# A change to a kernel

A Trainium2 kernel in raw Bass. Each change is traced through the code before it is run; then its result is given, and at the end why.

## The inputs

The reference program's inputs, by name, type and shape:

~~~text
L0_attn_x: float32 [1, 2048, 128]
L0_attn_W_in: float32 [2564, 128]
L0_attn_dw_weight: float32 [256, 4]
L0_attn_dw_bias: float32 [256]
L0_attn_W_out: float32 [128, 256]
L0_attn_skip: float32 [256]
L0_attn_dt_bias: float32 [4]
L0_attn_theta_raw: float32 [4, 128]
L0_attn_k_raw: float32 [4, 128]
L0_ffn_router_w: float32 [128, 8]
L0_ffn_router_b: float32 [8]
L0_ffn_sw1: float32 [128, 256]
L0_ffn_sb1: float32 [256]
L0_ffn_sw2: float32 [256, 128]
L0_ffn_sb2: float32 [128]
L0_ffn_rw1: float32 [8, 128, 256]
L0_ffn_rb1: float32 [8, 256]
L0_ffn_rw2: float32 [8, 256, 128]
L0_ffn_rb2: float32 [8, 128]
~~~

## The kernel

This version passes the check below. Parts that the changes do not touch are left out, as marked.

~~~python
from contextlib import ExitStack
import concourse.bass as bass
from concourse import mybir
F32 = mybir.dt.float32
ALU = mybir.AluOpType
ACT = mybir.ActivationFunctionType
AX = mybir.AxisListType
T, DM = 2048, 128
NH, HD, NS = 4, 64, 128
DI = NH * HD
TAPS = 4
NE, NX, HF = 8, 9, 256
TS = 128
GT = 4
NT, NG = T // TS, T // (TS * GT)
KP = GT * NH
GC = GT * TS
SL = TS + 1
MID = TS // 2
PC = KP * SL
DT_MIN, DT_MAX = 1e-4, 0.1
E_MAX = 0.11
PI = 3.141592653589793
K_MAX = 0.5
EPS_LN, EPS_L2 = 1e-5, 1e-8
HALO = TAPS - 1
COL_Z, COL_U, COL_DT, COL_BC = 0, DI, 2 * DI, 2 * DI + NH
DS = MID // 2
EXPERT_SLOT, EXPERT_SLOTS = 8, 7
MAT_OPS = 20
ROUTER_STAGES = 8
STEP_OPS = 3 * DS
UNITS = tuple((g, 0, GT) for g in range(NG - 1)) + ((NG - 1, 0, GT // 2), (NG - 1, GT // 2, GT))
EARLY, LAST = NG - 1, NG
ST = 4 * KP * 2
CHUNK = 4
CHUNKS = DS // CHUNK
CONV_AFTER = ((0, 2), (1, 3), (2, 5), (3, 6), (4, 7), (5, 8), (6, 8), (7, 8))
POOL_FILLS = ((0, 8), (8, 8), (16, 8))
LAST_FILL = (24, 8)
FILL_OPS = 8
POOL_FILL_OPS = 8 * len(POOL_FILLS)
FREE_AFTER = (6, 7)
PRODUCTS, COPIES, SUMS, NORMS, NORMS_C, TAIL, TAIL_O, TAIL_T, OUT = 1, 2, 0, 2, 4, 4, 5, 6, 7
MASK, UBAR, GATES, TILE_OUT, STATE_SUM, STATE = 2, 3, 5, 6, 7, 3
MID_STEPS = KP + OUT + 1
A_STATS, A_XN, A_XNT = KP - 2, KP - 1, KP
STEPS_OF = (MID_STEPS,) * (NG - 1) + (KP + 1,)
END = NT - 1
TURNED = NH * END
L_U, L_Z = KP + 4, KP + 6
F_INV, F_BETA, F_DEN, F_ALPHA = KP + 2, KP + 3, KP + 3, KP + 5
(F_STATS, F_XN, F_XNT, F_LOGITS, F_EXP, F_LOG1P, F_ROWS, F_BCAST, F_LOG, F_SCAN, F_CENTRE) = (
    0, 2, 4, 5, 6, 7, 8, 9, 14, 16, 18)
F_LOG_HEADS = F_BCAST + 1
BCAST_AT, DEN_AT = (9, 10, 12, 13), (11, 12, 14, 14)
WARM = (22, 3, 15)
def due(g, k, lag):
    c, r = divmod(k - lag - (NH - 1), NH)
    return [GT * g + c] if r == 0 and 0 <= c < GT else []
def view(t, offset, *dims):
    full = t[:]
    return bass.AP(tensor=full.tensor, offset=full.offset + offset,
                   ap=[list(full.ap[0])] + [[s, n] for s, n in dims])
def build(nc, x, w_inT, dw_wT, dw_bT, w_outT, skipT_in, dt_bias, theta_rawT, k_rawT,
          router_w, router_b, sw1, sb1T, sw2, sb2, rw1, rb1T, rw2, rb2, out):
    ctx = ExitStack()
    with ctx:
        def sb(name, *shape, dtype=F32):
            return ctx.enter_context(nc.sbuf_tensor(name, list(shape), dtype))
        def sem(name):
            return ctx.enter_context(nc.semaphore(name))
# ... lines 73 to 89 left out
        before = sb("before", 128, NE, NE)
# ... lines 91 to 95 left out
        xr = [sb(f"xr{i}", 128, GT, DM) for i in range(3)]
        xn = sb("xn", 128, GT, DM)
# ... lines 98 to 100 left out
        rstd = sb("rstd", 128, GT)
        shift = sb("shift", 128, GT)
# ... lines 103 to 106 left out
        DTN = 1
# ... lines 108 to 121 left out
        NSQ = len(sq)
        mm = [sb(f"mm{i}", NS, 4, 2, TS) for i in range(2)]
        big = sb("big", 128, 16 * 2 * TS)
        part = lambda i: big[:, i * 2 * TS:(i + 1) * 2 * TS].rearrange("p (i t) -> p i t", i=2)
# ... lines 126 to 161 left out
        def bank(name):
            return ctx.enter_context(nc.psum_tensor(name, [128, 512], F32))
        BC = [bank("BC0"), bank("BC1")]
        GV = [bank("GV0"), bank("GV1")]
        G_COLS, V_COLS = slice(0, TS), slice(TS, 3 * TS)
        RR = bank("RR")
        OO = bank("OO")
        YY = [RR, OO]
        HB = [bank("HB0"), bank("HB1")]
# ... lines 171 to 178 left out
        ln_var, ln_rstd, ln_xn = sem("ln_var"), sem("ln_rstd"), sem("ln_xn")
        h_ready, h_free = sem("h_ready"), sem("h_free")
# ... lines 181 to 188 left out
        mat_d, step, conv, conv_up, fill, fill_p = (sem(s) for s in ("mat_d", "step", "conv", "conv_up", "fill", "fill_p"))
# ... lines 190 to 193 left out
        r_done, tail_done, rts_done, rt_done, z_done, y1_done, op_done, x2_done, xi_done = (sem(s) for s in
            ("r_done", "tail_done", "rts_done", "rt_done", "z_done", "y1_done", "op_done", "x2_done",
             "xi_done"))
# ... lines 197 to 199 left out
        def coef2(f, kind, second):
            slot = MID + 1 + second if f else MID - second
            return view(ab, kind * PC + slot, (SL, KP), (2 if f else -2, DS))
        c1 = lambda f, second: coef2(f, 1 - f, second)
        c2 = lambda f, second: coef2(f, f, second)
        def entry(f, row, operand):
            comp = lambda role: f if role == "x" else 1 - f
            return view(big, ((2 * f + comp(operand)) * 2 + comp(row)) * DS * KP, (DS, KP), (1, DS))
        scr = lambda f, i: view(mm[f], i * DS * KP, (DS, KP), (1, DS))
        scr_x = lambda f: view(hist, f * DS * KP, (DS, KP), (1, DS))
# ... lines 210 to 224 left out
        HC = GT * MID
# ... lines 226 to 231 left out
        LN1, LN2 = 0, 1
        def ln_index(kind, g):
            if kind == LN1:
                return max(2 * g - 1, 0)
            return 2 * g + 2 if g < NG - 1 else NG + g
        acc_before = lambda u, e: NX * (GT * UNITS[u][0] + UNITS[u][1]) + e * (UNITS[u][2] - UNITS[u][1])
        whole = lambda u: u < EARLY
        banks_of = lambda u: GV if u == EARLY else YY
        hh_of = lambda u, n: hh[n % 2] if whole(u) else hh_half[n % 2]
        USE = {}
        def plan(*name):
            USE[name] = len(USE)
        def plan_early(g, k):
            if k == F_XNT:
                plan("xnT", g)
            if k == F_LOGITS:
                plan("logits", g)
            if k == F_ROWS:
                plan("rows", g)
            if g and k in BCAST_AT:
                plan("bcast", g, BCAST_AT.index(k))
# ... lines 253 to 305 left out
            def dma_x(g):
                if g >= 3:
                    sp.wait_ge(st_out, 16 * (g - 2))
                sp.dma_start(xr[g % 3][:], xv[g]).then_inc(ld_x[g], 16)
# ... lines 310 to 339 left out
        LD_S, LD_U, LD_W, LD_F = 3 * 16, 2 * 16, 4 * 16, 11 * 16
        @block.tensor
        def _(pe):
            uses = [0]
            def h_bank(*name):
                n = USE[name]
                assert n == uses[0]
                uses[0] += 1
                if n >= 2:
                    pe.wait_ge(h_free, n - 1)
                return HB[n % 2]
            def norm_T(kind, g):
                pe.wait_ge(ln_xn, ln_index(kind, g) + 1)
                hb = h_bank("xnT" if kind == LN1 else "xnT2", g)
                for c in range(*(UNITS[g][1:] if kind == LN2 else (0, GT))):
                    last = pe.transpose(hb[:, c * TS:(c + 1) * TS], xn[:, c, :], ident[:])
                last.then_inc(h_ready, 1)
            def front_early(g, k):
                if k == F_XNT:
                    norm_T(LN1, g)
                if k == F_LOGITS:
                    pe.wait_ge(h_free, h_read_of("xnT", g))
                    hb = h_bank("logits", g)
                    for c in range(GT):
                        last = pe.matmul(hb[:, NH * c:NH * c + NH],
                                         xnTs[g % 2][:, HALO + c * TS:HALO + (c + 1) * TS],
                                         winT[:, COL_DT:COL_DT + NH], start=True, stop=True)
                    last.then_inc(h_ready, 1)
                if k == F_ROWS:
                    pe.wait_ge(dt_done, g + 1)
                    hb = h_bank("rows", g)
                    pe.transpose(hb[0:KP, 0:TS], dtts[g % 2][:], ident[:]).then_inc(h_ready, 1)
                heads_at = BCAST_AT if g else range(F_BCAST, F_BCAST + NH)
                if k in heads_at:
# ... lines 374 to 376 left out
                    for c in range(GT):
                        row = NH * c + h
                        last = pe.matmul(hb[:, c * TS:(c + 1) * TS], ident[0:KP, row:row + 1].broadcast_to([KP, 128]),
                                         dtr, start=True, stop=True)
                    last.then_inc(h_ready if g else first_dt, 1)
            def keep_busy(n):
                for _ in range(n):
                    pe.transpose(GV[1][:, G_COLS], ident[:], ident[:])
            def u_part(g, i, j, hb):
                o = i * 2 * TS
                for k in range(TAPS):
                    last = pe.matmul(hb[:, j * 2 * TS:(j + 1) * 2 * TS], taps[:, k, j * 128:(j + 1) * 128],
                                     xnTs[g % 2][:, o + k:o + k + 2 * TS], start=(k == 0), stop=(k == TAPS - 1))
                return last
            def front_late(g, what, i):
                if g == 0:
                    pe.wait_ge(taps_done, 1)
                xt = xnTs[g % 2]
                o = i * 2 * TS
                hb = h_bank(what, g, i)
                if what == "u":
                    for j in range(2):
                        last = u_part(g, i, j, hb)
                if what == "z":
                    for j in range(2):
                        last = pe.matmul(hb[:, j * 2 * TS:(j + 1) * 2 * TS],
                                         winT[:, COL_Z + j * 128:COL_Z + (j + 1) * 128],
                                         xt[:, HALO + o:HALO + o + 2 * TS], start=True, stop=True)
                if what == "us":
                    pe.wait_ge(h_free, h_read_of("u", g, i))
                    for c in range(2):
                        for j in range(2):
                            last = pe.transpose(hb[:, c * DI + j * 128:c * DI + (j + 1) * 128],
                                                uT[:, j, o + c * TS:o + (c + 1) * TS], ident[:])
                last.then_inc(h_ready, 1)
            def router(u):
                pe.wait_ge(h_free, h_read_of("xnT2", u))
                hb = h_bank("router", u)
                for c in range(*UNITS[u][1:]):
                    last = pe.matmul(hb[:, NE * c:NE * c + NE], xnT2[:, c * TS:(c + 1) * TS], rw[:],
                                     start=True, stop=True)
                last.then_inc(h_ready, 1)
            def router_T(u):
                pe.wait_ge(w9_done, u + 1)
                hb = h_bank("w9T", u)
                for c in range(*UNITS[u][1:]):
                    last = pe.transpose(hb[0:NX, c * TS:(c + 1) * TS], w9[:, c, :], ident[:])
                last.then_inc(h_ready, 1)
            def hidden(u, e):
                if whole(u):
                    for i in range(2):
                        hb = h_bank("hidden", u, e, i)
                        pe.matmul(hb[:], w1[:, e, i * 128:(i + 1) * 128], xnT2[:], start=True, stop=True)\
                            .then_inc(h_ready, 1)
                else:
                    hb = h_bank("hidden", u, e)
                    if e == 0:
                        pe.wait_ge(h_free, h_read_of("xnT2", u))
                    cols = slice(UNITS[u][1] * TS, UNITS[u][2] * TS)
                    for i in range(2):
                        last = pe.matmul(hb[:, i * 2 * TS:(i + 1) * 2 * TS], w1[:, e, i * 128:(i + 1) * 128],
                                         xnT2[:, cols], start=True, stop=True)
                    last.then_inc(h_ready, 1)
            def expert_out(u, e):
                pe.wait_ge(h_free, h_read_of("hidden", u, e, 1) if whole(u) else h_read_of("hidden", u, e))
                g, c0, c1 = UNITS[u]
                n = u * NX + e
                h = hh_of(u, n)
                if e >= 2:
                    pe.wait_ge(acc, acc_before(u, e - 1))
                elif u == EARLY:
                    pe.wait_ge(gm_done, NT * NH)
                    pe.wait_ge(vt_done, TURNED)
                yb = banks_of(u)[n % 2]
                for c in range(c0, c1):
                    to = slice((c - c0) * TS, (c - c0 + 1) * TS)
                    for i in range(2):
                        last = pe.matmul(yb[:, to], h[:, i, to], w2[:, e, i, :],
                                         start=(i == 0), stop=(i == 1 and e != NE))
                    if e == NE:
                        last = pe.matmul(yb[:, to], w9T[:, c * TS:(c + 1) * TS], b2[:], start=False, stop=True)
                last.then_inc(y_ready, 1)
            def proj(q):
                g, k = divmod(q, KP)
                c, h = divmod(k, NH)
                if q >= 2:
# ... lines 463 to 471 left out
            def sums(tile):
                q = NH * tile
                hb = h_bank("sums", tile)
                pe.wait_ge(sq_done, q + NH)
                for i in range(2):
                    for h in range(NH):
                        last = pe.matmul(hb[32 * h:32 * h + 1, 0:2 * TS], ones[:],
                                         sq[(q + h) % NSQ][:, 2 * i:2 * i + 2, :], start=(i == 0), stop=(i == 1))
                last.then_inc(h_ready, 1)
            def gv(q):
                v, w, b = vt[q % 2], wt[q % 8], GV[q % 2]
                pe.wait_ge(wv_done, q + 1)
                if q >= 2:
                    pe.wait_ge(gm_done, q - 1)
                    pe.wait_ge(vt_done, min(q - 1, TURNED))
                for i in range(2):
                    last = pe.matmul(b[:, G_COLS], v[:, i, :], w[:, i, :], start=(i == 0), stop=(i == 1))
                if q < TURNED:
                    for i in range(2):
                        last = pe.transpose(b[:, TS * (1 + i):TS * (2 + i)], v[:, i, :], ident[:])
                last.then_inc(gv_done, 1)
            def norms_back(tile):
                pe.wait_ge(h_free, h_read_of("sums", tile))
                hb = h_bank("norms", tile)
                for i in range(2):
                    last = pe.transpose(hb[:, i * TS:(i + 1) * TS], rrow[:, i, :], ident[:])
                last.then_inc(h_ready, 1)
            def norms_C(tile):
                pe.wait_ge(inv_done, tile + 1)
                hb = h_bank("normsC", tile)
                for h in range(NH):
                    last = pe.matmul(hb[h % 2 * HD:(h % 2 + 1) * HD, h // 2 * TS:(h // 2 + 1) * TS],
                                     rinv[:, 1, h:h + 1].broadcast_to([128, HD]), ident[:], start=True, stop=True)
                last.then_inc(h_ready, 1)
            head = lambda h: slice(h * HD, (h + 1) * HD)
            rows = lambda h: slice((h % 2) * HD, (h % 2 + 1) * HD)
            def tail_R(tile):
                pe.wait_ge(ub_done, tile + 1)
                pe.wait_ge(vt_done, min(NH * (tile + 1), TURNED))
                if tile:
                    pe.wait_ge(z_done, tile)
                    pe.wait_ge(acc, GT * NX * (tile // GT))
                for h in range(NH):
                    last = pe.matmul(RR[rows(h), (h // 2) * 2 * NS:(h // 2 + 1) * 2 * NS], ub[tile % 2][:, head(h)],
                                     vts[(NH * tile + h) % 8], start=True, stop=True)
                last.then_inc(r_done, 1)
            def tail_O(tile):
# ... lines 519 to 524 left out
                if tile:
                    pe.wait_ge(x2_done, tile)
                for h0 in range(0, NH, 2):
                    for j in range(3):
# ... lines 529 to 537 left out
            def tail_T(tile):
                pe.wait_ge(rts_done, tile + 1)
                for i in range(2):
                    for j in range(2):
                        last = pe.transpose(RR[:, i * DI + j * 128:i * DI + (j + 1) * 128], rts[:, j, i, :], ident[:])
                last.then_inc(rt_done, 1)
            def op(tile):
                g, c = divmod(tile, GT)
                pe.wait_ge(skip_done, g + 1)
                pe.wait_ge(y1_done, tile + 1)
                for i in range(2):
                    pe.matmul(OO[:, 2 * TS:2 * TS + DM], uT[:, i, c * TS:(c + 1) * TS], woT[:, i, :],
                              start=(i == 0), stop=False)
                for i in range(2):
                    last = pe.matmul(OO[:, 2 * TS:2 * TS + DM], y1[tile % 2][:, i, :], woT[:, i, :],
                                     start=False, stop=(i == 1))
                last.then_inc(op_done, 1)
# ... lines 555 to 648 left out
        def _(act):
            uses = [0]
            def h_read(*name):
                n = USE[name]
                assert n == uses[0]
                uses[0] += 1
                act.wait_ge(h_ready, n + 1)
                return HB[n % 2]
            by_tile = lambda t: t.rearrange("p (c t) -> p c t", c=GT)
            def front_early(g, k):
# ... lines 659 to 701 left out
                if g == 0 and 0 <= k - F_LOG_HEADS < NH:
                    h = k - F_LOG_HEADS
                    act.wait_ge(den_done, h + 1)
                    act.activation(logs_of(h), logs_of(h), ACT.Ln, bias=1.0).then_inc(ln_den, 1)
                if g and k == F_LOG:
                    act.wait_ge(den_done, NH * (g + 1))
                    act.activation(lden[:], lden[:], ACT.Ln, bias=1.0).then_inc(ln_den, 1)
            def head_powers():
                for h in range(NH):
                    act.wait_ge(lcum, h + 1)
                    act.activation(powers_of(PC, h), logs_of(h), ACT.Exp, scale=-1.0).then_inc(inv_den, 1)
                    act.activation(powers_of(0, h), logs_of(h), ACT.Exp).then_inc(de_done, 1)
            def inverse_den(g):
                act.wait_ge(lcum, NH + 2 * g)
                act.wait_ge(wv_done, KP * g)
                for f in range(2):
                    last = act.activation(powers_at(PC, f), logs_at(f), ACT.Exp, scale=-1.0)
                last.then_inc(inv_den, 1)
            def running_den(g):
                for f in range(2):
                    last = act.activation(powers_at(0, f), logs_at(f), ACT.Exp)
                last.then_inc(de_done, 1)
            def front_late(g, what, i):
                hb = h_read(what, g, i)
                tiles = slice(i * 2 * TS, (i + 1) * 2 * TS)
                by_half = lambda t: t[:].rearrange("p (j t) -> p j t", j=2)
                before = GT * (g - 1) + 2 * (i + 1)
                if what == "u":
                    if g:
                        act.wait_ge(op_done, before)
                    for j in range(2):
                        last = act.activation(uT[:, j, tiles], by_half(hb)[:, j, :], ACT.Silu, bias=biasu[:, j:j + 1])
                if what == "z":
                    if g:
                        act.wait_ge(gate_done, before)
                    last = act.activation(szT[:, :, tiles], by_half(hb), ACT.Silu)
                if what == "us":
                    if g:
                        act.wait_ge(ub_done, before)
                    last = act.activation(us[:, 2 * i:2 * i + 2, :], hb[:].rearrange("p (c d) -> p c d", c=2), ACT.Copy)
                last.then_inc(h_free, 1)
# ... lines 743 to 756 left out
            def pair(q):
                act.wait_ge(bc_ready, q + 1)
                if q and q % KP == 0:
                    act.wait_ge(y_ready, NX * (q // KP))
                b = BC[q % 2]
                if q >= NSQ:
                    act.wait_ge(h_ready, h_read_of("sums", (q - NSQ) // NH))
                if q % KP == 0:
                    act.wait_ge(conv, CHUNKS * (q // KP + 1))
                act.activation(sq[q % NSQ], b[:].rearrange("p (j t) -> p j t", j=4), ACT.Square).then_inc(sq_done, 1)
            def vt_copy(q):
                act.wait_ge(gv_done, q + 1)
                if q >= 8:
                    act.wait_ge(tail_done, (q - 8) // NH + 1)
                act.activation(vts[q % 8][:], GV[q % 2][:, V_COLS].rearrange("p (i n) -> p i n", i=2), ACT.Copy)\
                    .then_inc(vt_done, 1)
            def sums_copy(tile):
                hb = h_read("sums", tile)
                if tile:
                    act.wait_ge(h_free, h_read_of("norms", tile - 1))
                act.activation(rrow[:], hb[:, 0:2 * TS].rearrange("p (j t) -> p j t", j=2), ACT.Copy)\
                    .then_inc(h_free, 1)
            def norms_copy(tile):
                hb = h_read("norms", tile)
                if tile:
                    act.wait_ge(inv_done, tile)
                act.activation(nsq[:], view(hb, 0, (TS, 2), (32, NH)), ACT.Identity, bias=eps_l2[:]).then_inc(h_free, 1)
            def norms_C_copy(tile):
                hb = h_read("normsC", tile)
                if tile:
                    act.wait_ge(gate_done, tile)
                act.activation(rcb[:], hb[:, 0:2 * TS].rearrange("p (i t) -> p i t", i=2), ACT.Copy)\
                    .then_inc(h_free, 1)
            def rts_copy(tile):
                act.wait_ge(r_done, tile + 1)
                if tile:
                    act.wait_ge(rt_done, tile)
                act.activation(rts[:], RR[:].rearrange("p (j i n) -> p j i n", j=2, i=2), ACT.Copy)\
                    .then_inc(rts_done, 1)
            def norm2(u):
                hb = h_read("xnT2", u)
                g, c0, c1 = UNITS[u]
                if 0 < u < LAST:
                    act.wait_ge(y_ready, NX * u)
                act.activation(xnT2[:, c0 * TS:c1 * TS], hb[:, c0 * TS:c1 * TS], ACT.Copy).then_inc(h_free, 1)
            def router_read(u):
                hb = h_read("router", u)
                g, c0, c1 = UNITS[u]
                act.activation(lg[:, c0:c1], hb[:, c0 * NE:c1 * NE].rearrange("p (c e) -> p c e", e=NE), ACT.Copy)\
                    .then_inc(h_free, 1)
            def router_exp(u):
                g, c0, c1 = UNITS[u]
                act.wait_ge(lg_c, u + 1)
                act.activation(el[:, c0:c1], ls[:, c0:c1], ACT.Exp).then_inc(el_done, 1)
            def router_T(u):
                hb = h_read("w9T", u)
                cols = slice(UNITS[u][1] * TS, UNITS[u][2] * TS)
                act.activation(w9T[:, cols], hb[0:NX, cols], ACT.Copy).then_inc(h_free, 1)
            def gelus(u, e):
# ... lines 816 to 820 left out
                if whole(u):
                    act.activation(h[:, 0, :], hb[:], ACT.Gelu, bias=b1[:, e, 0:1]).then_inc(h_free, 1)
                    hb = h_read("hidden", u, e, 1)
                    act.activation(h[:, 1, :], hb[:], ACT.Gelu, bias=b1[:, e, 1:2]).then_inc(h_free, 1)
                else:
                    for i in range(2):
# ... lines 827 to 830 left out
            act.wait_ge(ld_s, LD_S)
            act.activation(sgt[:, 2 * NH:4 * NH], sgt[:, 0:2 * NH], ACT.Exp, scale=-1.0).then_inc(prep_a, 1)
            act.wait_ge(cst_g, 1)
            act.wait_ge(prep, 1)
# ... lines 835 to 843 left out
            for g in range(NG):
# ... lines 845 to 855 left out
                    for tile in due(g, k - 1, SUMS):
                        sums_copy(tile)
                    for tile in due(g, k - 1, TAIL):
                        rts_copy(tile)
                    if g + 1 < NG:
                        front_early(g + 1, k - 1)
                        if k - 1 == L_Z:
                            front_late(g + 1, "u", 0)
                            front_late(g + 1, "z", 0)
                        if k == F_INV:
                            inverse_den(g + 1)
                        if k == F_DEN:
                            running_den(g + 1)
                if g + 1 < NG:
                    front_late(g + 1, "us", 0)
                    front_late(g + 1, "u", 1)
                    front_late(g + 1, "z", 1)
                    norm2(g)
                    router_read(g)
                    front_late(g + 1, "us", 1)
                    for e in range(NX):
                        if e == NE:
                            router_T(g)
                        gelus(g, e)
                        if e == 0:
                            router_exp(g)
                        for n, last in CONV_AFTER:
                            if e == last:
                                convert(g + 1, n)
            norm2(EARLY)
            norms_copy(END)
# ... lines 887 to 905 left out
        def _(dve):
            chain = [0]
            def link(ins):
                chain[0] += 1
                ins.then_inc(dve_chain, 1)
                dve.wait_ge(dve_chain, chain[0])
            def norm_stats(kind, u):
                g, c0, c1 = UNITS[u] if kind == LN2 else (u, 0, GT)
                xg = xr[g % 3]
                if kind == LN1:
                    dve.wait_ge(ld_x[g], 16)
                if ln_index(kind, u):
                    dve.wait_ge(ln_xn, ln_index(kind, u))
                for c in range(GT) if kind == LN1 else (c1 - 1,):
                    last = dve.bn_stats(stats[:, c, :], xg[:, c, :])
                link(last)
                for c in range(c0, c1):
                    last = dve.bn_aggr(mv[:, c, :], stats[:, c, :])
                link(last)
                dve.tensor_scalar(mv[:, c0:c1, 1], mv[:, c0:c1, 1], EPS_LN, None, ALU.add).then_inc(ln_var, 1)
            def norm_apply(kind, u):
                g, c0, c1 = UNITS[u] if kind == LN2 else (u, 0, GT)
                xg = xr[g % 3]
                n = ln_index(kind, u)
                dve.wait_ge(ln_rstd, n + 1)
                if kind == LN2:
                    last = ("xnT", u + 1) if whole(u) else ("xnT2", u - 1)
                else:
                    last = ("xnT2", g - 2) if g >= 2 else ("xnT", g - 1)
                if n:
                    dve.wait_ge(h_ready, USE[last] + 1)
                for c in range(c0, c1):
                    last = dve.tensor_scalar(xn[:, c, :], xg[:, c, :], mv[:, c, 0:1], rstd[:, c:c + 1],
                                             ALU.subtract, ALU.mult)
                last.then_inc(ln_xn, 1)
            def front_early(g, k):
                if k == F_STATS:
# ... lines 943 to 971 left out
            def first_denominators(h):
                dve.wait_ge(first_id, h + 1)
                dve.tensor_tensor(den_of(h), view(DT0[h], 0, (TS, GT), (MID, 2), (1, MID)), den_of(h), ALU.mult)\
                    .then_inc(den_done, 1)
            def denominators(g, h):
                dve.wait_ge(h_free, h_read_of("bcast", g, h))
                dve.tensor_tensor(den_of(h), den_of(h), view(ab, DTN + h * SL, (NH * SL, GT), (MID, 2), (1, MID)),
                                  ALU.mult).then_inc(den_done, 1)
            def head_sums(h):
                dve.wait_ge(ln_den, h + 1)
                for f in range(2):
                    run = view(lden, NH * HC + h * HC if f else (h + 1) * HC - 1, (1 if f else -1, HC))
                    last = dve.tensor_tensor_scan(run, keep[:, 0:HC], run, 0.0, ALU.mult, ALU.add if f else ALU.subtract)
                last.then_inc(lcum, 1)
            def head_coefficients():
                head = lambda t, o: view(t, o, (NH * SL, GT), (1, TS))
                for h in range(NH):
                    dt = view(DT0[h], 0, (TS, GT), (1, TS))
                    dve.wait_ge(inv_den, h + 1)
                    dve.tensor_tensor(head(ab, PC + 1 + h * SL), dt, head(de, PC + 1 + h * SL), ALU.mult)\
                        .then_inc(beta_done, 1)
                    dve.wait_ge(de_done, h + 1)
                    last = dve.scalar_tensor_tensor(out=head(ab, h * SL + 1), in0=dt, scalar=avec[:, h:h + 1],
                                                    in1=head(de, h * SL), op0=ALU.mult, op1=ALU.mult)
                last.then_inc(ab_done, 1)
            def beta(g):
                dve.wait_ge(inv_den, NH + g)
                dve.tensor_tensor(view(ab, PC + 1, (SL, KP), (1, TS)), view(de, PC + 1, (SL, KP), (1, TS)),
                                  view(ab, DTN, (SL, KP), (1, TS)), ALU.mult).then_inc(beta_done, 1)
            def alpha(g):
                dve.wait_ge(beta_done, NH + g)
                dve.wait_ge(de_done, NH + g)
                for h in range(NH):
                    last = dve.scalar_tensor_tensor(out=view(ab, h * SL + 1, (NH * SL, GT), (1, TS)),
                                                    in0=view(de, h * SL, (NH * SL, GT), (1, TS)),
                                                    scalar=avec[:, h:h + 1],
                                                    in1=view(ab, DTN + h * SL, (NH * SL, GT), (1, TS)),
                                                    op0=ALU.mult, op1=ALU.mult)
                last.then_inc(ab_done, 1)
            W0 = 2 * PC
            def identity_states():
                for op in range(2):
                    for col in range(2):
                        one = 1.0 if op == col else 0.0
                        dve.memset(view(start, 2 * KP * op + col, (4 * KP, 2), (2, KP)), one)
                        last = dve.memset(view(pr, W0 * op + SL * col + MID, (2 * SL, KP), (1, 1)), one)
                return last
            def matrices(g, part):
                def after(n):
                    dve.wait_ge(mat_d, MAT_OPS * g + n)
                if part == 0:
                    dve.wait_ge(ab_done, g + 1)
                    if g:
                        dve.wait_ge(wv_done, KP * g)
                        dve.wait_ge(h_ready, h_read_of("sums", GT * g - 1))
                    for f in range(2):
                        dve.tensor_tensor(scr(f, 0), c1(f, 0), c2(f, 0), ALU.mult).then_inc(mat_d, 1)
                    for f in range(2):
                        dve.tensor_tensor(scr_x(f), c1(f, 1), c2(f, 0), ALU.mult).then_inc(mat_d, 1)
                if part == 1:
                    for f in range(2):
                        after(1 + f)
                        dve.tensor_scalar(scr(f, 1), scr(f, 0), -1.0, 1.0, ALU.mult, ALU.add).then_inc(mat_d, 1)
                    for f in range(2):
                        after(3 + f)
                        dve.tensor_scalar(entry(f, "x", "x"), scr_x(f), -1.0, 1.0, ALU.mult, ALU.add)\
                            .then_inc(mat_d, 1)
                    for f in range(2):
                        after(5 + f)
                        dve.tensor_tensor(scr(f, 0), c1(f, 1), scr(f, 1), ALU.mult).then_inc(mat_d, 1)
                    for f in range(2):
                        after(7 + f)
                        dve.tensor_tensor(scr_x(f), c2(f, 1), entry(f, "x", "x"), ALU.mult).then_inc(mat_d, 1)
                if part == 2:
                    for f in range(2):
                        after(9 + f)
                        dve.scalar_tensor_tensor(out=entry(f, "x", "v"), in0=scr(f, 0), scalar=-1.0, in1=c1(f, 0),
                                                 op0=ALU.mult, op1=ALU.subtract).then_inc(mat_d, 1)
                    for f in range(2):
                        after(11 + f)
                        dve.tensor_tensor(entry(f, "v", "x"), c2(f, 0), scr_x(f), ALU.add).then_inc(mat_d, 1)
                    for f in range(2):
                        after(13 + f)
                        dve.tensor_tensor(scr(f, 0), c2(f, 1), entry(f, "x", "v"), ALU.mult).then_inc(mat_d, 1)
                    for f in range(2):
                        after(17 + f)
                        dve.tensor_tensor(entry(f, "v", "v"), scr(f, 1), scr(f, 0), ALU.add).then_inc(mat_d, 1)
                    after(MAT_OPS)
            def step_products(g, i):
                if g or i:
                    dve.wait_ge(step, STEP_OPS * g + 3 * i)
                now, o = state_at(i - 1) if i else (start, 0)
                for operand, to in enumerate((tpA, tpB)):
                    dve.tensor_tensor(view(to, 0, (1, ST)),
                                      view(now, o + operand * 2 * KP, (4 * KP, 2), (0, 2), (1, 2 * KP)),
                                      view(big, i + operand * 2 * KP * DS, (4 * KP * DS, 2), (DS, 2 * KP), (0, 2)),
                                      ALU.mult).then_inc(step, 1)
            def step_sums(g, i):
                n = i // CHUNK - len(ring)
                if n >= 0 and i % CHUNK == 0:
                    dve.wait_ge(conv, CHUNKS * g + n + 1)
                to, o = state_at(i)
                dve.wait_ge(step, STEP_OPS * g + 3 * i + 2)
                dve.tensor_tensor(view(to, o, (1, ST)), view(tpB, 0, (1, ST)), view(tpA, 0, (1, ST)), ALU.add)\
                    .then_inc(step, 1)
            filled = [0]
            def fill_op(*args):
                if filled[0] >= 2:
                    dve.wait_ge(fill, filled[0] - 1)
                dve.tensor_tensor(*args).then_inc(fill, 1)
                filled[0] += 1
            def pair(q):
                o = (q % KP) * SL
                dve.wait_ge(sq_done, q + 1)
                v = view(BC[q % 2], 2 * TS, (TS, 2), (1, TS))
                dve.tensor_tensor(v, v, view(de, o, (PC + 1, 2), (1, TS)), ALU.mult).then_inc(vc_done, 1)
            def causal_g(q):
                dve.wait_ge(gv_done, q + 1)
                dve.wait_ge(vt_done, min(q + 1, TURNED))
                if q >= 8:
                    dve.wait_ge(tail_done, (q - 8) // NH + 1)
                dve.tensor_tensor(gts[q % 8], GV[q % 2][:, G_COLS], causal[:], ALU.mult).then_inc(gm_done, 1)
            def products(q):
                o = (q % KP) * 2 * SL
                if q >= 2:
                    dve.wait_ge(wv_done, q - 1)
                dve.wait_ge(vc_done, q + 1)
                m, y = mm[q % 2], BC[q % 2]
                dve.tensor_tensor(m[:, 0:2], view(y, TS, (TS, 2), (0, 2), (1, TS)),
                                  view(pr, o + 1, (-1, 2), (SL, 2), (1, TS)), ALU.mult)
                dve.tensor_tensor(m[:, 2:4], view(y, 0, (3 * TS, 2), (0, 2), (1, TS)),
                                  view(pr, W0 + o + 1, (0, 2), (SL, 2), (1, TS)), ALU.mult).then_inc(mul_done, 1)
            def state_sum(tile):
                dve.wait_ge(rt_done, tile + 1)
                if tile:
                    dve.wait_ge(xi_done, tile + 1)
                dve.tensor_tensor(zz[:], xi[tile % 2][:], RR[:].rearrange("p (i d) -> p i d", i=2), ALU.add)\
                    .then_inc(z_done, 1)
            def state(tile):
                k = NH * (tile % GT)
                dve.wait_ge(tr_done, tile // GT + 1)
                dve.wait_ge(z_done, tile)
                pick = lambda col: view(tr, col * 2 * KP + k, (KP, 2), (1, NH), (0, HD))
                full = lambda t: t[:].rearrange("p i (h d) -> p i h d", h=NH)
                dve.tensor_tensor(full(x1), pick(0), view(zz, 0, (0, 2), (HD, NH), (1, HD)), ALU.mult)
                dve.tensor_tensor(full(x2), pick(1), view(zz, DI, (0, 2), (HD, NH), (1, HD)), ALU.mult)\
                    .then_inc(x_done, 1)
                dve.wait_ge(x_done, tile)
                dve.tensor_tensor(xi[tile % 2][:], x1[:], x2[:], ALU.add).then_inc(xi_done, 1)
            def tile_out(tile):
                dve.wait_ge(tail_done, tile + 1)
                dve.wait_ge(gate_done, tile + 1)
                if tile >= 2:
                    dve.wait_ge(op_done, tile - 1)
                dve.tensor_tensor(y1[tile % 2][:], OO[:, 0:2 * TS].rearrange("p (i t) -> p i t", i=2),
                                  gate[tile % 2][:], ALU.mult).then_inc(y1_done, 1)
            def residual(tile):
                dve.wait_ge(op_done, tile + 1)
                xg = xr[(tile // GT) % 3][:, tile % GT, :]
                dve.tensor_tensor(xg, OO[:, 2 * TS:2 * TS + DM], xg, ALU.add).then_inc(x2_done, 1)
                g, c = divmod(tile, GT)
                if c and (g, c) != UNITS[LAST][:2]:
                    dve.wait_ge(x2_done, tile)
                    dve.bn_stats(stats[:, c - 1, :], xr[(tile // GT) % 3][:, c - 1, :])
            def router_max(u):
                g, c0, c1 = UNITS[u]
                at, n = slice(c0, c1), c1 - c0
                dve.wait_ge(h_free, h_read_of("router", u))
                link(dve.tensor_tensor(lg[:, at], lg[:, at], view(rb, 0, (0, n), (1, NE)), ALU.add))
                link(dve.tensor_reduce(lm[:, at], lg[:, at], AX.X, ALU.max))
                dve.tensor_tensor(ls[:, at], lg[:, at], view(lm, c0, (1, n), (0, NE)), ALU.subtract).then_inc(lg_c, 1)
            def router_stage(u, stage):
                g, c0, c1 = UNITS[u]
# ... lines 1145 to 1156 left out
                if stage == 2:
                    dve.tensor_tensor(cmp[:, at], cmp[:, at], tie[:, at], ALU.add).then_inc(router_d, 1)
                if stage == 3:
                    dve.tensor_reduce(rank[:, at], cmp[:, at], AX.X, ALU.add).then_inc(router_d, 1)
                if stage == 4:
                    dve.wait_ge(el_done, u + 1)
                    dve.tensor_reduce(esum[:, at], el[:, at], AX.X, ALU.add).then_inc(router_d, 1)
                if stage == 5:
                    dve.reciprocal(einv[:, at], esum[:, at]).then_inc(router_d, 1)
# ... lines 1166 to 1174 left out
            def add_expert(u, e, c):
# ... lines 1176 to 1185 left out
                dve.scalar_tensor_tensor(out=xg, in0=yb[:, (c - c0) * TS:(c - c0 + 1) * TS], scalar=w9[:, c, e:e + 1],
                                         in1=xg, op0=ALU.mult, op1=ALU.add).then_inc(acc, 1)
            def add_half(u, e):
                for c in range(*UNITS[u][1:]):
                    add_expert(u, e, c)
            def between(g, slot):
                if g and slot < ROUTER_STAGES:
                    router_stage(g - 1, slot)
                e, c = divmod(slot - EXPERT_SLOT, EXPERT_SLOTS)
                if g and 0 <= e < NX and c < GT:
                    add_expert(g - 1, e, c)
# ... lines 1197 to 1212 left out
            dve.tensor_tensor(avec[:], theta[:], theta[:], ALU.mult).then_inc(prep, 1)
            dve.wait_ge(prep, 1)
            front_early(0, F_XN)
            dve.wait_ge(ld_u, LD_U)
            for k in range(TAPS):
                last = dve.tensor_tensor(taps[:, k, :], taps[:, k, :], winT[:, COL_U:COL_U + DI], ALU.mult)
            last.then_inc(taps_done, 1)
            for k in range(F_XNT, F_BCAST):
                front_early(0, k)
            first_denominators(0)
            for h in range(1, NH):
                first_denominators(h)
                head_sums(h - 1)
            head_sums(NH - 1)
            head_coefficients()
            for part in range(3):
                matrices(0, part)
            for g in range(NG):
                for i in range(DS):
                    step_products(g, i)
                    between(g, 2 * i)
                    step_sums(g, i)
                    between(g, 2 * i + 1)
                dve.wait_ge(conv_up, g + 1)
                for part in range(8):
                    if part == 1:
                        dve.wait_ge(conv, CHUNKS * (g + 1))
                    fill_part(fill_op, 0, *LAST_FILL, part)
                dve.wait_ge(fill, FILL_OPS * (g + 1))
                dve.wait_ge(fill_p, POOL_FILL_OPS * (g + 1))
                for k in range(STEPS_OF[g]):
# ... lines 1244 to 1263 left out
                        if k == F_BETA:
                            beta(g + 1)
                        if k == F_ALPHA:
                            alpha(g + 1)
                    else:
                        if k == A_STATS:
                            dve.wait_ge(x2_done, GT * g + GT // 2)
                            norm_stats(LN2, EARLY)
                        if k == A_XN:
                            norm_apply(LN2, EARLY)
                if g + 1 < NG:
                    dve.wait_ge(x2_done, GT * (g + 1))
                    norm_stats(LN2, g)
                    state_sum(GT * (g + 1) - 1)
                    matrices(g + 1, 0)
                    norm_apply(LN2, g)
                    matrices(g + 1, 1)
                    router_max(g)
                    matrices(g + 1, 2)
            causal_g(NT * NH - 1)
            tile_out(END - 1)
            state_sum(END - 1)
            router_max(EARLY)
            state(END)
            residual(END - 1)
            tile_out(END)
            for stage in range(ROUTER_STAGES):
                router_stage(EARLY, stage)
            residual(END)
            dve.wait_ge(x2_done, NT)
            norm_stats(LN2, LAST)
            add_half(EARLY, 0)
            norm_apply(LN2, LAST)
            for e in range(1, 5):
# ... lines 1298 to 1308 left out
        def _(pool):
            chain = [0]
            def link(ins):
                chain[0] += 1
                ins.then_inc(pool_chain, 1)
                pool.wait_ge(pool_chain, chain[0])
            def rstd_of(n, c0=0, c1=GT):
                pool.wait_ge(ln_var, n + 1)
                if n:
                    pool.wait_ge(ln_xn, n)
                pool.tensor_tensor(rstd[:, c0:c1], mv[:, c0:c1, 1], mhalf[:, c0:c1], ALU.pow).then_inc(ln_rstd, 1)
            def scale_and_shift(n):
                pool.wait_ge(ln_var, n + 1)
                pool.wait_ge(ln_xn, n)
                pool.tensor_tensor(rstd[:], mv[:, :, 1], mhalf[:, 0:GT], ALU.pow)
                link(pool.tensor_scalar(shift[:], mv[:, :, 0], -1.0, None, ALU.mult))
                pool.tensor_tensor(shift[:], shift[:], rstd[:], ALU.mult).then_inc(ln_rstd, 1)
            def crossings(g):
                p, d = pr, de
# ... lines 1328 to 1341 left out
                pool.tensor_tensor(tr[:, :, 0, :], tra[:, 0], tra[:, 1], ALU.subtract)
                pool.tensor_tensor(tr[:, :, 1, :], tra[:, 2], tra[:, 3], ALU.subtract).then_inc(tr_done, 1)
            def wv(q):
                pool.wait_ge(mul_done, q + 1)
                if q >= 8:
                    pool.wait_ge(tail_done, (q - 8) // NH + 1)
                m = mm[q % 2]
                pool.tensor_tensor(wt[q % 8][:], m[:, 0], m[:, 3], ALU.add)
                if q >= 2:
                    pool.wait_ge(gv_done, q - 1)
                pool.tensor_tensor(vt[q % 2][:], view(m, 5 * TS, (-3 * TS, 2), (1, TS)),
                                   view(m, 3 * TS, (TS, 2), (1, TS)), ALU.subtract).then_inc(wv_done, 1)
            filled = [0]
            def fill_op(*args):
                if filled[0] >= 2:
                    pool.wait_ge(fill_p, filled[0] - 1)
                pool.tensor_tensor(*args).then_inc(fill_p, 1)
                filled[0] += 1
            def skip_gate(g):
                if g == 0:
                    pool.wait_ge(ld_w, LD_W)
                else:
                    pool.wait_ge(w9_done, g)
                pool.wait_ge(h_free, h_read_of("us", g, 1))
                for i in range(2):
                    last = pool.tensor_scalar(uT[:, i, :], uT[:, i, :], skipT[:, i:i + 1], None, ALU.mult)
                link(last)
                pool.tensor_tensor(uT[:], uT[:], szT[:], ALU.mult).then_inc(skip_done, 1)
            def fills(g):
                skip_gate(g)
                for i0, n in POOL_FILLS:
                    pool.wait_ge(conv, CHUNKS * g + (i0 + n) // CHUNK)
                    for part in range(8):
                        fill_part(fill_op, 4 * TS, i0, n, part)
            def ubar(tile):
                g, c = divmod(tile, GT)
                pool.wait_ge(h_free, h_read_of("norms", tile))
                pool.tensor_tensor(rinv[:].rearrange("p i h -> p (i h)"), nsq[:].rearrange("p i h -> p (i h)"),
                                   mhalf[:], ALU.pow).then_inc(inv_done, 1)
                pool.wait_ge(inv_done, tile + 1)
                link(pool.tensor_tensor(du[:], rinv[:, 0, :], dtts[g % 2][:, NH * c:NH * c + NH], ALU.mult))
                if tile >= 2:
                    pool.wait_ge(tail_done, tile - 1)
                pool.tensor_tensor(ub[tile % 2][:].rearrange("p (h d) -> p h d", h=NH),
                                   us[:, c, :].rearrange("p (h d) -> p h d", h=NH),
                                   view(du, 0, (1, NH), (0, HD)), ALU.mult).then_inc(ub_done, 1)
            def gates(tile):
                c = tile % GT
                pool.wait_ge(h_free, h_read_of("normsC", tile))
                if tile >= 2:
                    pool.wait_ge(y1_done, tile - 1)
                pool.tensor_tensor(gate[tile % 2][:], rcb[:], szT[:, :, c * TS:(c + 1) * TS], ALU.mult)\
                    .then_inc(gate_done, 1)
# ... lines 1395 to 1408 left out
            for g in range(NG):
                fills(g)
                crossings(g)
                for k in range(MID_STEPS):
                    for tile in due(g, k, UBAR):
                        ubar(tile)
                    for tile in due(g, k, GATES):
                        gates(tile)
                    if g == NG - 1 and k == A_XN:
                        rstd_of(ln_index(LN2, EARLY), *UNITS[EARLY][1:])
                    if k < KP:
                        wv(KP * g + k)
                    if g + 1 < NG and k == F_STATS:
                        scale_and_shift(ln_index(LN1, g + 1))
                if g + 1 < NG:
                    rstd_of(ln_index(LN2, g))
            rstd_of(ln_index(LN2, LAST), *UNITS[LAST][1:])
def kernel(**inputs):
    import numpy as np
    import concourse.bacc as bacc
    from concourse.bass_utils import run_bass_kernel_spmd
    a = {n.split("_", 1)[1]: np.asarray(v) for n, v in inputs.items()}
    hidden_cols = lambda v: v.reshape(-1, 2, 128).transpose(2, 0, 1)
    laid = {
        "x": a["attn_x"], "w_inT": a["attn_W_in"].T, "dw_wT": a["attn_dw_weight"].T,
        "dw_bT": a["attn_dw_bias"].reshape(2, 128).T,
        "w_outT": a["attn_W_out"].T, "skipT_in": a["attn_skip"].reshape(2, 128).T, "dt_bias": a["attn_dt_bias"],
        "theta_rawT": a["attn_theta_raw"].T, "k_rawT": a["attn_k_raw"].T,
        "router_w": a["ffn_router_w"], "router_b": a["ffn_router_b"],
        "sw1": a["ffn_sw1"], "sb1T": hidden_cols(a["ffn_sb1"])[:, 0], "sw2": a["ffn_sw2"], "sb2": a["ffn_sb2"],
        "rw1": a["ffn_rw1"], "rb1T": hidden_cols(a["ffn_rb1"]), "rw2": a["ffn_rw2"], "rb2": a["ffn_rb2"],
    }
    nc = bacc.Bacc("TRN2", target_bir_lowering=False, num_devices=1)
    arrays, args = {}, {}
    for name, v in laid.items():
        v = np.ascontiguousarray(v)
        arrays[f"in_{name}"] = v
        args[name] = nc.dram_tensor(f"in_{name}", v.shape, mybir.dt.from_np(v.dtype), kind="ExternalInput").ap()
    args["out"] = nc.dram_tensor("out_0", (1, T, DM), F32, kind="ExternalOutput").ap()
    build(nc, **args)
    r = run_bass_kernel_spmd(nc, [arrays], core_ids=[0])
    return r.results[0]["out_0"]
~~~

## The check

Each version is built for the chip and then run in the instruction-level simulator with its race detector on. The run must end, and the outputs must be finite and agree with the reference within bounds. A version can fail by a data race, a semaphore race, a deadlock, NaN or inf, wrong values, a read of memory that it has not written, or a refusal by the build. The simulator fills memory that was never written with NaN and refuses most reads of bytes that still belong to an earlier tile.

## Change 1, to the kernel above

~~~diff
--- before.py
+++ after.py
@@ -27,7 +27,7 @@
 COL_Z, COL_U, COL_DT, COL_BC = 0, DI, 2 * DI, 2 * DI + NH
 DS = MID // 2
 EXPERT_SLOT, EXPERT_SLOTS = 8, 7
-MAT_OPS = 20
+MAT_OPS = 18
 ROUTER_STAGES = 8
 STEP_OPS = 3 * DS
 UNITS = tuple((g, 0, GT) for g in range(NG - 1)) + ((NG - 1, 0, GT // 2), (NG - 1, GT // 2, GT))
@@ -793,6 +793,13 @@
                     act.wait_ge(rt_done, tile)
                 act.activation(rts[:], RR[:].rearrange("p (j i n) -> p j i n", j=2, i=2), ACT.Copy)\
                     .then_inc(rts_done, 1)
+            def norm2_apply(g):
+                act.wait_ge(ln_rstd, ln_index(LN2, g) + 1)
+                act.wait_ge(h_ready, USE[("xnT", g + 1)] + 1)
+                for c in range(GT):
+                    last = act.activation(xn[:, c, :], xr[g % 3][:, c, :], ACT.Identity, bias=shift[:, c:c + 1],
+                                          scale=rstd[:, c:c + 1])
+                last.then_inc(ln_xn, 1)
             def norm2(u):
                 hb = h_read("xnT2", u)
                 g, c0, c1 = UNITS[u]
@@ -868,6 +875,7 @@
                             running_den(g + 1)
                 if g + 1 < NG:
                     front_late(g + 1, "us", 0)
+                    norm2_apply(g)
                     front_late(g + 1, "u", 1)
                     front_late(g + 1, "z", 1)
                     norm2(g)
@@ -1031,31 +1039,30 @@
                 if part == 1:
                     for f in range(2):
                         after(1 + f)
-                        dve.tensor_scalar(scr(f, 1), scr(f, 0), -1.0, 1.0, ALU.mult, ALU.add).then_inc(mat_d, 1)
+                        dve.scalar_tensor_tensor(out=scr(f, 1), in0=scr(f, 0), scalar=1.0, in1=c1(f, 1),
+                                                 op0=ALU.subtract, op1=ALU.mult).then_inc(mat_d, 1)
                     for f in range(2):
                         after(3 + f)
                         dve.tensor_scalar(entry(f, "x", "x"), scr_x(f), -1.0, 1.0, ALU.mult, ALU.add)\
                             .then_inc(mat_d, 1)
                     for f in range(2):
-                        after(5 + f)
-                        dve.tensor_tensor(scr(f, 0), c1(f, 1), scr(f, 1), ALU.mult).then_inc(mat_d, 1)
-                    for f in range(2):
                         after(7 + f)
                         dve.tensor_tensor(scr_x(f), c2(f, 1), entry(f, "x", "x"), ALU.mult).then_inc(mat_d, 1)
                 if part == 2:
                     for f in range(2):
+                        after(5 + f)
+                        dve.tensor_tensor(entry(f, "x", "v"), scr(f, 1), c1(f, 0), ALU.subtract).then_inc(mat_d, 1)
+                    for f in range(2):
                         after(9 + f)
-                        dve.scalar_tensor_tensor(out=entry(f, "x", "v"), in0=scr(f, 0), scalar=-1.0, in1=c1(f, 0),
-                                                 op0=ALU.mult, op1=ALU.subtract).then_inc(mat_d, 1)
+                        dve.tensor_tensor(entry(f, "v", "x"), c2(f, 0), scr_x(f), ALU.add).then_inc(mat_d, 1)
+                if part == 3:
                     for f in range(2):
                         after(11 + f)
-                        dve.tensor_tensor(entry(f, "v", "x"), c2(f, 0), scr_x(f), ALU.add).then_inc(mat_d, 1)
+                        dve.tensor_tensor(scr(f, 1), c2(f, 1), entry(f, "x", "v"), ALU.mult).then_inc(mat_d, 1)
                     for f in range(2):
-                        after(13 + f)
-                        dve.tensor_tensor(scr(f, 0), c2(f, 1), entry(f, "x", "v"), ALU.mult).then_inc(mat_d, 1)
-                    for f in range(2):
-                        after(17 + f)
-                        dve.tensor_tensor(entry(f, "v", "v"), scr(f, 1), scr(f, 0), ALU.add).then_inc(mat_d, 1)
+                        after(15 + f)
+                        dve.scalar_tensor_tensor(out=entry(f, "v", "v"), in0=scr(f, 1), scalar=1.0, in1=scr(f, 0),
+                                                 op0=ALU.add, op1=ALU.subtract).then_inc(mat_d, 1)
                     after(MAT_OPS)
             def step_products(g, i):
                 if g or i:
@@ -1225,7 +1232,7 @@
                 head_sums(h - 1)
             head_sums(NH - 1)
             head_coefficients()
-            for part in range(3):
+            for part in range(4):
                 matrices(0, part)
             for g in range(NG):
                 for i in range(DS):
@@ -1276,10 +1283,10 @@
                     norm_stats(LN2, g)
                     state_sum(GT * (g + 1) - 1)
                     matrices(g + 1, 0)
-                    norm_apply(LN2, g)
                     matrices(g + 1, 1)
+                    matrices(g + 1, 2)
                     router_max(g)
-                    matrices(g + 1, 2)
+                    matrices(g + 1, 3)
             causal_g(NT * NH - 1)
             tile_out(END - 1)
             state_sum(END - 1)
@@ -1421,7 +1428,7 @@
                     if g + 1 < NG and k == F_STATS:
                         scale_and_shift(ln_index(LN1, g + 1))
                 if g + 1 < NG:
-                    rstd_of(ln_index(LN2, g))
+                    scale_and_shift(ln_index(LN2, g))
             rstd_of(ln_index(LN2, LAST), *UNITS[LAST][1:])
 def kernel(**inputs):
     import numpy as np
~~~

### Trace

**Step 1. Hunks in diff order.**
- `MAT_OPS` goes from 20 to 18. It sets the base of every `mat_d` wait in `after`.
- New ACT function `norm2_apply(g)` reads `xr[g % 3]`, `shift` and `rstd`, writes `xn`, waits on `ln_rstd` and `h_ready`, and increments `ln_xn`.
- Its call sits in the ACT group loop between `front_late(g + 1, "us", 0)` and `front_late(g + 1, "u", 1)`.
- `matrices` is rewritten over `scr`, `scr_x`, `entry` and `mat_d`, with a part 3.
- The first group runs `range(4)` parts.
- The DVE group tail drops `norm_apply(LN2, g)` and runs parts 0, 1, 2, `router_max`, 3.
- Pool replaces `rstd_of(ln_index(LN2, g))` by `scale_and_shift(...)`.

**Step 2. Count of `mat_d`.** Part 0 gives increments 1-2 (`scr(f,0)`) and 3-4 (`scr_x`). Part 1 gives 5-6 (`scr(f,1)`), 7-8 (`entry xx`) and 9-10 (`scr_x` again). Part 2 gives 11-12 (`entry xv`) and 13-14 (`entry vx`). Part 3 gives 15-16 (`scr(f,1)` again) and 17-18 (`entry vv`). The total is 18, equal to `MAT_OPS`. For g=0 `after(MAT_OPS)` waits for 18; for g=1 op 5 waits for 18+1 and the last wait is 36; for g=3 it is 72. No wait exceeds what was issued before it.

**Step 3. Is each operand of the new chain ordered?** The Trainium skill's VectorE page says the pipeline drain does not make a same-engine read-after-write safe, so each edge needs a semaphore.
- Op 5+f reads `scr(f,0)` and waits `after(1+f)`, its producer.
- Op 7+f reads `scr_x` after 3+f. Op 9+f overwrites `scr_x` and reads `entry xx`, with `after(7+f)`. That wait covers both the producer and the last reader.
- Op 11+f reads `scr(f,1)` and waits `after(5+f)`.
- Op 13+f reads `scr_x` and waits `after(9+f)`.
- Op 15+f overwrites `scr(f,1)` and reads `entry xv`. `after(11+f)` covers the writer of `xv`, which is also the last reader of the old `scr(f,1)`.
- Op 17+f reads `scr(f,1)` with `after(15+f)`. It reads `scr(f,0)`, written by ops 1-2 and no longer overwritten, which op 5+f's waits already covered.

No edge is left open, f=1 included: op 16 waits for 12, op 18 waits for 16.

**Step 4. Are the values the same?** Write s = c1(f,0)·c2(f,0). Formerly xv = -(1-s)·c1(f,1) - c1(f,0). Now `scr(f,1)` = (s-1)·c1(f,1), and xv = `scr(f,1)` - c1(f,0), which is equal. Formerly vv = (1-s) + c2(f,1)·xv. Now (c2(f,1)·xv + 1) - s, which is equal. `op1=ALU.subtract` takes the first result minus `in1`, the direction the replaced `xv` line already needed. The immediate 1.0 and two SBUF tensors starting at partition 0 use the same instruction form as before. Values agree up to rounding.

**Step 5. Does writing `xv` and `vx` before `router_max` reach `big` too early?** The entries span eight blocks of 512, all 4096 columns of `big`, and `part(i)` slices of it serve buffers whose declarations are omitted. `state_sum(GT * (g + 1) - 1)` still comes before part 0 and waits `rt_done` for the group's last tile. Part 0 also waits `wv_done` and the last `sums`. Part 1 was already writing `entry xx` after those same waits, before `router_max`. TensorE matmuls complete in program order, so `rt_done` also covers TensorE instructions issued before that transpose. This was the likeliest effect of the regrouping, and those waits hold it. `step_products(g+1, 0)` follows the part 3 wait for all 18, so moving that wait did not uncover the reader.

**Step 6. Who writes `shift` and `rstd` for `norm2_apply`?** Indices: LN1 takes 0, 1, 3, 5; LN2 takes 2, 4, 6 for whole units, then 7 and 8. For g=0 Pool runs `scale_and_shift(2)`: `wait_ge(ln_var, 3)`, `wait_ge(ln_xn, 2)`, then `rstd`, then `shift = -mean`, linked, then `shift *= rstd` with the increment to `ln_rstd`. The GPSIMD page warns of stale reads of partitions written by another core; each operand here stays in the same partitions. ACT waits `ln_rstd` >= 3, so it sees both. The earlier reader of both buffers is apply 1, closed by `ln_xn` >= 2. For g=2 the numbers are 7, 6 and 7. The removed `rstd_of` carried the same two waits.

**Step 7. Formula.** ACTIVATE computes func(scale·in + bias), so Identity gives x·rstd - mean·rstd, the old subtract and multiply. [128,1] operands are allowed for scale and bias, per the ScalarE page. `mv[:, :, 0]` comes from `bn_aggr`, linked before the `ln_var` increment.

**Step 8. `xr` and `xn` hazards.** `norm_stats(LN2, g)` waits `x2_done` >= 4(g+1), then `ln_var` and `ln_rstd` carry that order to ACT, so the residual writes precede the reads. `xn`'s previous reader is `norm_T(LN1, g+1)`; `wait_ge(h_ready, USE[("xnT", g + 1)] + 1)` closes it, the same condition that DVE's `last` used. The next reader is `norm_T(LN2, g)`, which waits `ln_xn` >= 2g+3. The next writes to `xr[g % 3]` are expert sums. Their wait is in the omitted lines of `add_expert`; the products they add depend on `hidden`, `xnT2` and so on `ln_xn`. `mv` is next written by `norm_stats` at index 2g+3, which waits `ln_xn` >= 2g+3, after the Pool reads.

**Step 9. Can `ln_xn` increments be confused?** Increment 2g+3 comes from ACT, after Pool waited for 2g+2. The next apply needs statistics that wait for 2g+3. EARLY (7) and LAST (8) remain on DVE, with `wait_ge(ln_xn, 7)` and 8 before their statistics. One increment is pending at a time. ACT's early-front body is omitted, so the LN1 application is not examined.

**Step 10. Deadlock?** ACT now blocks on `ln_rstd` before "u",1. That needs `residual` of tile 4g+3, hence `op_done` = 4(g+1). `front_late(g + 1, "u", 1)` already waited for `op_done` >= `before` = 4g+4 at this place, so TensorE's `op` cannot need ACT's later work. After it, DVE waits for `residual`, then runs `norm_stats` before `state_sum` and `router_max`; Pool reaches its call after its step loop. The `h_ready` target is an older use that ACT's own later bank reads have passed. `router_max(g)` waits for `router_read`, which follows `norm2_apply`, and nothing there needs part 3. The bank order is unchanged, since `norm2_apply` makes no `h_read`.

**Step 11. Weighing.** No fault was found. The riskiest new access is ACT's write of `xn` beside TensorE's transposes, closed by the `h_ready` wait on `("xnT", g + 1)`; next is the reused `scr(f,1)`, closed by `after(11+f)`. Remaining doubt lies in omitted lines that might rely on DVE having done the apply, or on a fixed `mat_d` number. The forecast is that the version passes.

Verdict before the run: it passes the check (chance of passing: 88 in 100).

### Result

The version failed with a data race.

~~~text
PsumBankConflict: PSUM bank conflict (core 0): PE WRITE(RR) and the earlier DVE READ(RR) both use PSUM bank 4, partitions 0-31, and nothing orders them: the earlier instruction is DVE instruction #319 and engine PE is only synchronized with DVE instructions through #318.
Prior Instruction I-4469 : DVE TensorTensor wait:S[xi_done]>=4 out=[dt.float32@zz_set:[[512, 128], [1, 512]]] in=[dt.float32@xi1_set:[[512, 128], [1, 512]], dt.float32@RR_set:[[512, 128], [1, 512]]] op=AluOpType.add  update:S[z_done]++1
Current Instruction I-714 :  PE Matmult wait:S[h_free]>=38 out=[dt.float32@RR_set:[[512, 128], [1, 128]]] in=[dt.float32@w2_set:[[2304, 128], [1, 128]], dt.float32@gtm_set:[[1024, 128], [1, 128]]] start_tensor_calc=True stop_tensor_calc=False tile_size=(128, 128) tile_position=(0, 0) 
~~~

## Trying a fix

The current instruction is TensorE's first `expert_out(0, 0)` matmul, writing `RR` through `YY[0]`. The prior one is `state_sum(3)`, DVE #319, reading `RR`; it waits `xi_done` >= 4. TensorE is synchronized with DVE only through #318, the `norm_stats(LN2, 0)` increment of `ln_var`. Formerly `norm_apply` on DVE followed `state_sum`, so `ln_xn` carried that read to `norm_T`, `hidden` and the expert matmuls. Removing that call for `norm2_apply` on ACT leaves the chain `ln_var`, `ln_rstd`, `ln_xn`, which starts before `state_sum`. A repair must put the `RR` read ahead of that chain. A `z_done` wait in `expert_out` would also serve, but swapping two DVE lines restores the old order in every group without a new wait. The last units keep DVE's apply.

~~~diff
--- before.py
+++ after.py
@@ -1281,6 +1281,6 @@
                 if g + 1 < NG:
                     dve.wait_ge(x2_done, GT * (g + 1))
+                    state_sum(GT * (g + 1) - 1)
                     norm_stats(LN2, g)
-                    state_sum(GT * (g + 1) - 1)
                     matrices(g + 1, 0)
                     matrices(g + 1, 1)
~~~

The `ln_var` increment now follows the `RR` read in DVE order, and Pool, ACT and TensorE inherit it before any expert write. No count changes. `state_sum` needs `rt_done` of the group's last tile, whose `rts_copy` ACT issues inside its step loop, before `norm2_apply`; `op_done` for that tile already lies later on TensorE, so no cycle appears. The remaining risk is a hidden race on `big` from writing `xv` and `vx` before `router_max`. Chance of passing: 88 in 100.

The patched version passed the check.

The pass confirms the swap: `ln_var` now follows the `RR` read, so the race is cured. It does not test a chip, where the patched version was not run. The argument that the swap makes no cycle also rests on TensorE's main loop and the head of ACT's step loop, which are left out; the pass shows only that the run ended. The cause's "must put the `RR` read ahead of that chain" is false: a `z_done` wait in `expert_out` leaves the chain alone. "Restores the old order" holds only in that `state_sum` again comes before the `ln_xn` increment: it now precedes `norm_stats`, which it used to follow, and part 0, which used to precede the apply on DVE, is still not covered by that increment.

## Why change 1 failed

The rule is on the Trainium skill's PSUM page: hardware does not arbitrate between two engines that access one bank and quadrant at the same time; it raises an error, and data can be wrong. Before the change, the DVE order from `state_sum` to `norm_apply` protected the bank, since experts with e < 2 in a whole unit wait only on `h_free`.

On a chip. Results could be wrong; whether the accesses actually meet there was not run.

The trace in hindsight. The failing place, `expert_out`'s first write to `RR`, was visited by no step. Step 5 quoted `state_sum(GT * (g + 1) - 1)` but asked only whether `big` was free, never who next writes the bank it reads. Step 8 followed the removed `norm_apply` only for `xr`, `xn` and `mv`, as if those were all that its `ln_xn` increment protected. Step 10 even noted `norm_stats` before `state_sum`, but tested blocking, not lost order.

Step 11 ranked the `xn` write riskiest and left its remaining doubt to omitted lines, although `expert_out` is printed, as are `YY = [RR, OO]` and the branches `if e >= 2` and `elif u == EARLY`. Its finding of no fault was false.

The recount of steps 2, 3, 6 and 9 holds.

To carry over. When an operation moves to another engine, list every earlier instruction on the old engine that its semaphore increment used to cover, and check each consumer of that increment, PSUM bank reuse included, against the new chain's starting point.
